# A change to a kernel

A Trainium2 kernel in raw Bass. Each change is traced through the code before it is run; then its result is given, and at the end why.

## The inputs

From the reference program:

~~~python
kernel_name = 'mk_adaln_ffn_d1_seqx_r2_9873a9'
~~~

The reference program's inputs, by name, type and shape:

~~~text
x: float32 [8, 512, 2048]
itok_B_3_7: int32 [8]
L0_cond_A: float32 [8, 2048, 16]
L0_cond_B: float32 [8, 16, 2048]
L0_ffn_weight: float32 [2048, 2048]
L0_ffn_bias: float32 [2048]
L0_ffn_gate_w: float32 [8, 2048]
L0_ffn_in_channel_scale: float32 [8, 2048]
L0_ffn_out_channel_scale: float32 [8, 2048]
~~~

## The kernel

This version passes the check below.

~~~python
from contextlib import ExitStack
import concourse.bass as bass
from concourse import mybir
P = 128
F32 = mybir.dt.float32
F16 = mybir.dt.float16
BF16 = mybir.dt.bfloat16
I32 = mybir.dt.int32
ALU = mybir.AluOpType
ACT = mybir.ActivationFunctionType
AX = mybir.AxisListType
def adaln_ffn(nc, x, ids, lora_a, lora_b, weight, bias, gate_w, ics, ocs, out):
    NB, S, H = x.shape
    NA, O, R = lora_a.shape
    E = gate_w.shape[0]
    C = H // P
    T = S // P
    QW = 512
    Q = O // QW
    CQ = C // Q
    RE = R * E
    BW = R + E
    CT = 32
    PARTS = 3
    K2 = PARTS * PARTS * E
    UN = Q * T
    WT = O // P
    HALF = C // 2
    OSB = 2
    XTB = 4
    assert CQ * CT == P and BW <= CT and XTB == CQ
    assert RE == P and NB * R == P and H == O and Q * CQ == C and CQ == T == 4 and NB == 8
    x_v = x.rearrange("b (t p) h -> b p t h", p=P)
    out_v = out.rearrange("b (t p) h -> b p t h", p=P)
    a_v = lora_a.rearrange("a (p c) r -> a p (c r)", c=C)
    w_v = weight.rearrange("(w p) h -> w p h", p=P)
    gate_v = gate_w.rearrange("e (p c) -> p e c", c=C)
    ics_v = ics.rearrange("e (p c) -> p e c", c=C)
    with ExitStack() as ctx:
        def sb(name, shape, dt):
            return ctx.enter_context(nc.sbuf_tensor(name, shape, dt))
        def ps(name, shape, dt):
            return ctx.enter_context(nc.psum_tensor(name, shape, dt))
        def sem(name):
            return ctx.enter_context(nc.semaphore(name))
        wt = sb("sign_w_T", [P, C, O], F16)
        xb = sb("x_rows", [P, 2, T, H], F32)
        bc = sb("bx_logit_weights", [P, C, NB, BW], F32)
        bcur = sb("bx_logit_weights_now", [P, 2, C, CT], F32)
        asel = sb("a_selected", [P, NB, C, R], F32)
        icss = sb("in_scale_scaled", [P, E, C], F32)
        icsb = sb("in_scale_entry", [P, E * C], F32)
        gate = sb("gate_cols", [P, E, C], F32)
        g = sb("g_parts", [P, 2, 2, C, RE], F16)
        gtmp = sb("g_full", [P, 2, CQ, RE], F32)
        m = sb("m_rows", [P, O], F32)
        xT = sb("x_T", [P, XTB, T, P], F32)
        biasb = sb("bias_rows", [P, O], F32)
        oparts = sb("out_scale_stack", [K2, O], BF16)
        pT = sb("p_T", [P, 2, T, P], F32)
        rT = sb("r_T", [K2, 2, T, P], BF16)
        work = sb("work", [P, (OSB + 2) * QW], F32)
        oscale = work[:, 0:OSB * QW].rearrange("p (n q) -> p n q", n=OSB)
        scaled = work[:, OSB * QW:(OSB + 2) * QW].rearrange("p (n q) -> p n q", n=2)
        sgn = work[:, 0:H].bitcast(F16).rearrange("p (n h) -> p n h", n=2)
        bsel = m
        acols = bc[:].rearrange("p c b w -> p (c b w)")[:, 0:C * P].rearrange("p (c n) -> p c n", c=C)
        ident = sb("ident", [P, P], F32)
        ident16 = sb("ident16", [P, P], F16)
        identb = sb("identb", [P, P], BF16)
        rw = sb("b_to_logits", [P, NB, E], F32)
        ga = sb("gate_a", [P, E], F32)
        diag = sb("batch_diag", [P, NB], F32)
        absmax = sb("absmax", [P, NB + 1], F32)
        allmax = sb("allmax", [P, NB + 1], F32)
        pow2 = sb("pow2", [P, NB + 1], F32)
        upscale = sb("upscale", [P, NB + 1], F32)
        unscale = sb("unscale", [P, NB], F32)
        unow = sb("unscale_now", [P, 2], F32)
        idrow = sb("id_row", [1, NB], I32)
        bxl = sb("bx_logits", [P, T, BW], F32)
        mx = sb("logit_max", [P, T], F32)
        ex = sb("exps", [P, T, E], F32)
        sm = sb("exp_sum", [P, T], F32)
        rs = sb("exp_sum_inv", [P, T], F32)
        rt = sb("routing", [P, T, E], F32)
        rd = sb("routing_rest", [P, T, E], F32)
        rparts = sb("routing_parts", [P, T, PARTS, PARTS, E], BF16)
        pn = sb("p_rows", [P, T, R, E], F32)
        ofull = biasb[0:E, :]
        op16 = [g[0:E, 1, 0].rearrange("p c n -> p (c n)").bitcast(BF16),
                g[0:E, 1, 1].rearrange("p c n -> p (c n)").bitcast(BF16),
                pT[0:E].rearrange("p a t n -> p (a t n)").bitcast(BF16)]
        accs = pn[:].rearrange("p t r e -> p (t r e)")
        fold = sb("tile_fold", [P, BW], F32)
        psM = ps("ps_m", [P, 2, QW], F32)
        psT = ps("ps_x_T", [P, 2, QW], F32)
        psPre = ps("ps_pre", [P, QW], F32)
        psOs = ps("ps_oscale", [P, QW], F32)
        psP = ps("ps_p_T", [P, T, P], F32)
        psS = ps("ps_small", [P, QW], F32)
        psA = psP[:].rearrange("p t n -> p (t n)")
        psB = [psM[:, 0], psM[:, 1], psT[:, 0], psT[:, 1]]
        acc = psS[:, 0:T * BW].rearrange("p (t w) -> p t w", t=T)
        psR = psS[:, QW // 2:QW].bitcast(BF16).rearrange("p (t n) -> p t n", t=T)
        psW = [psPre[:].bitcast(F16).rearrange("p (c n) -> p c n", c=HALF),
               psOs[:].bitcast(F16).rearrange("p (c n) -> p c n", c=HALF)]
        ids_in = sem("ids_in")
        gate_in = sem("gate_in")
        ics_in = sem("ics_in")
        bias_in = sem("bias_in")
        ocs_in = sem("ocs_in")
        a_in = sem("a_in")
        b_in = sem("b_in")
        w_in = [sem(f"w_in{i}") for i in range(4)]
        x_in = [[sem(f"x_in{i}_{q}") for q in range(Q)] for i in range(2)]
        stored = [[sem(f"stored{i}_{q}") for q in range(Q)] for i in range(2)]
        osplit = sem("osplit")
        ostack_in = sem("ostack_in")
        ident_ok = sem("ident_ok")
        opart_ok = sem("opart_ok")
        max_ok = sem("max_ok")
        allmax_ok = sem("allmax_ok")
        acols_ok = sem("acols_ok")
        bcur_zero = sem("bcur_zero")
        fold_ok = sem("fold_ok")
        ga_done = sem("ga_done")
        prep = sem("prep")
        rw_ok = sem("rw_ok")
        scale_ok = sem("scale_ok")
        ics_scaled = sem("ics_scaled")
        icsb_ok = sem("icsb_ok")
        bcmm_done = sem("bcmm_done")
        btr_done = sem("btr_done")
        bt_ok = sem("bt_ok")
        bc_ok = sem("bc_ok")
        sign_ok = sem("sign_ok")
        wtr_done = sem("wtr_done")
        wt_ok = sem("wt_ok")
        bcur_ok = sem("bcur_ok")
        gfull_ok = sem("gfull_ok")
        ghigh_ok = sem("ghigh_ok")
        glow_ok = sem("glow_ok")
        xtr_done = sem("xtr_done")
        xT_ok = sem("xT_ok")
        bx_done = sem("bx_done")
        acc_ok = sem("acc_ok")
        fold_done = sem("fold_done")
        m_done = sem("m_done")
        m_ok = sem("m_ok")
        chain = sem("chain")
        exp_in = sem("exp_in")
        exp_ok = sem("exp_ok")
        rp_ok = sem("rp_ok")
        pr_done = sem("pr_done")
        pT_ok = sem("pT_ok")
        rT_ok = sem("rT_ok")
        pre_done = sem("pre_done")
        os_done = sem("os_done")
        oscale_ok = sem("oscale_ok")
        mul_done = sem("mul_done")
        xbias_ok = sem("xbias_ok")
        out_ok = sem("out_ok")
        block = ctx.enter_context(nc.Block())
        UNITS = [[2 * s, 2 * s + 1] if 2 * s < C else [] for s in range(UN)]
        FOLD = C // 2
        SOFT = FOLD + 1
        PTR = SOFT + 3
        class Step:
            def __init__(self, j, par):
                self.j, self.par = j, par
            def at(self, per, c):
                if isinstance(self.j, int):
                    return per * (2 * self.j + self.par) + c
                return self.j * (2 * per) + (per * self.par + c)
            def half(self, per, c):
                return self.j * per + c
        def steps(eng, body):
            with eng.Fori(0, NB // 2 - 1) as j:
                body(Step(j, 0), True, True)
                body(Step(j, 1), True, True)
            body(Step(NB // 2 - 1, 0), True, False)
            body(Step(NB // 2 - 1, 1), False, False)
        @block.sync
        def _(sp):
            def load_x(b, par, q, who):
                return sp.dma_start(xb[:, par, :, q * QW:(q + 1) * QW],
                                    who[:, :, q * QW:(q + 1) * QW]).then_inc(x_in[par][q], 16)
            sp.dma_start(idrow[:], ids.rearrange("(a b) -> a b", a=1)).then_inc(ids_in, 16)
            sp.dma_start(icss[:], ics_v).then_inc(ics_in, 16)
            for w in range(WT):
                if w == 1:
                    sp.wait_ge(ids_in, 16)
                    for b in range(NB):
                        a = sp.value_load(idrow[0:1, b:b + 1], min_val=0, max_val=NA - 1)
                        sp.dma_start(asel[:, b].rearrange("p c r -> p (c r)"),
                                     a_v[bass.ds(a, 1)].rearrange("a p n -> (a p) n")).then_inc(a_in, 16)
                        sp.dma_start(bsel[b * R:(b + 1) * R, :],
                                     lora_b[bass.ds(a, 1)].rearrange("a r i -> (a r) i")).then_inc(b_in, 16)
                    sp.dma_start(gate[:], gate_v).then_inc(gate_in, 16)
                if w >= 4:
                    sp.wait_ge(sign_ok, w - 3)
                sp.dma_start(xb[:, 1, w % 4, :], w_v[w]).then_inc(w_in[w % 4], 16)
                if w % 4 == 1:
                    load_x(0, 0, w // 4, x_v[0])
                if w == 6:
                    sp.dma_start(ofull, ocs).then_inc(ocs_in, 16)
                if w == 10:
                    sp.wait_ge(opart_ok, 3)
                    for i in range(PARTS):
                        for jj in range(PARTS):
                            row = (i * PARTS + jj) * E
                            sp.dma_start(oparts[row:row + E, :], op16[jj]).then_inc(ostack_in, 16)
                    sp.dma_start(biasb[:], bias.rearrange("(a o) -> a o", a=1).broadcast_to([P, O])).then_inc(bias_in, 16)
            sp.wait_ge(sign_ok, WT)
            for q in range(Q):
                load_x(1, 1, q, x_v[1])
            def body(k, ahead, ahead2):
                b = k.at(1, 0)
                src_out = out_v[b] if isinstance(b, int) else out_v[bass.ds(b, 1)].rearrange("b p t h -> (b p) t h")
                def reload(q):
                    b2 = k.at(1, 2)
                    src = x_v[b2] if isinstance(b2, int) else x_v[bass.ds(b2, 1)].rearrange("b p t h -> (b p) t h")
                    sp.wait_ge(stored[k.par][q], k.half(16, 16))
                    load_x(b2, k.par, q, src)
                for q in range(Q):
                    sp.wait_ge(out_ok, k.at(UN, T * (q + 1)))
                    sp.dma_start(src_out[:, :, q * QW:(q + 1) * QW],
                                 xb[:, k.par, :, q * QW:(q + 1) * QW]).then_inc(stored[k.par][q], 16)
                    if ahead2 and q >= 1:
                        reload(q - 1)
                if ahead2:
                    reload(Q - 1)
            steps(sp, body)
            for par in range(2):
                for q in range(Q):
                    sp.wait_ge(stored[par][q], 16 * (NB // 2))
        @block.gpsimd
        def _(pool):
            nc.gpsimd.memset(ident[:], 0.0).then_inc(ident_ok, 1)
            pool.wait_ge(ident_ok, 1)
            nc.gpsimd.affine_select(out=ident[:], in_=ident[:], compare_op=ALU.not_equal, fill=1.0, base=0,
                                    pattern=[[-1, P]], channel_multiplier=1).then_inc(ident_ok, 1)
            pool.wait_ge(ident_ok, 2)
            nc.gpsimd.tensor_copy(ident16[:], ident[:]).then_inc(ident_ok, 1)
            nc.gpsimd.tensor_copy(identb[:], ident[:]).then_inc(ident_ok, 1)
            nc.gpsimd.memset(bcur[:], 0.0).then_inc(bcur_zero, 1)
            for jj in range(CQ):
                sl = slice(jj * CT, jj * CT + BW)
                if jj == 0:
                    nc.gpsimd.tensor_copy(fold[:], ident[:, sl]).then_inc(fold_ok, 1)
                else:
                    pool.wait_ge(fold_ok, jj)
                    nc.gpsimd.tensor_tensor(fold[:], fold[:], ident[:, sl], ALU.add).then_inc(fold_ok, 1)
            pool.wait_ge(max_ok, 2)
            nc.gpsimd.partition_all_reduce(allmax[:], absmax[:], P, bass.bass_isa.ReduceOp.max).then_inc(allmax_ok, 1)
            pool.wait_ge(scale_ok, 1)
            nc.gpsimd.tensor_tensor(icss[:], icss[:], upscale[:, NB:NB + 1].unsqueeze(2).broadcast_to([P, E, C]),
                                    ALU.mult).then_inc(ics_scaled, 1)
            pool.wait_ge(ics_scaled, 1)
            def scale_for(b, count, before):
                if before is not None:
                    pool.wait_ge(gfull_ok, before)
                u = upscale[:, b:b + 1] if isinstance(b, int) else upscale[:, bass.ds(b, 1)]
                nc.gpsimd.tensor_tensor(icsb[:], icss[:].rearrange("p e c -> p (e c)"), u.broadcast_to([P, E * C]),
                                        ALU.mult).then_inc(icsb_ok, 1)
                pool.wait_ge(icsb_ok, count)
            def g_full(b, par, grp, gate_count):
                a = asel[:, b] if isinstance(b, int) else asel[:, bass.ds(b, 1)].rearrange("p b c r -> p (b c) r")
                a = a[:, grp * CQ:(grp + 1) * CQ, :].unsqueeze(3).broadcast_to([P, CQ, R, E])
                for c in range(CQ):
                    cc = grp * CQ + c
                    i = nc.gpsimd.tensor_tensor(gtmp[:, grp % 2, c].rearrange("p (r e) -> p r e", e=E), a[:, c],
                                                icsb[:, cc:E * C:C].unsqueeze(1).broadcast_to([P, R, E]), ALU.mult)
                i.then_inc(gfull_ok, 1)
            def take_weights(b, par):
                src = bc[:, :, b, :] if isinstance(b, int) else bc[:, :, bass.ds(b, 1), :].rearrange("p c b w -> p c (b w)")
                nc.gpsimd.tensor_copy(bcur[:, par, :, 0:BW], src).then_inc(bcur_ok, 1)
                u = unscale[:, b:b + 1] if isinstance(b, int) else unscale[:, bass.ds(b, 1)]
                nc.gpsimd.tensor_copy(unow[:, par:par + 1], u).then_inc(bcur_ok, 1)
            for b in range(2):
                for grp in range(Q):
                    if b == 1 and grp == 0:
                        pool.wait_ge(ostack_in, 16 * K2 // E)
                    if grp == 0:
                        scale_for(b, b + 1, Q * b if b else None)
                    if 4 * b + grp >= 2:
                        pool.wait_ge(glow_ok, 4 * b + grp - 1)
                    g_full(b, b % 2, grp, None)
                    if 4 * b + grp == 1:
                        pool.wait_ge(bc_ok, 2)
                        take_weights(0, 0)
                        take_weights(1, 1)
            pool.wait_ge(bias_in, 16)
            def body(k, ahead, ahead2):
                if ahead2:
                    pool.wait_ge(bx_done, k.at(Q, Q))
                    pool.wait_ge(m_ok, k.at(Q, Q))
                    take_weights(k.at(1, 2), k.par)
                for s in range(UN):
                    q, t = divmod(s, T)
                    if s == 0:
                        pool.wait_ge(xtr_done, k.at(UN, UN))
                    xs = xb[:, k.par, t, q * QW:(q + 1) * QW]
                    nc.gpsimd.tensor_tensor(xs, xs, biasb[:, q * QW:(q + 1) * QW], ALU.add).then_inc(xbias_ok, 1)
                    if ahead2 and t == 1:
                        pool.wait_ge(glow_ok, k.at(Q, 2 * Q + q - 1))
                        if q == 0:
                            scale_for(k.at(1, 2), k.at(1, 3), k.at(Q, 2 * Q))
                        g_full(k.at(1, 2), k.par, q, None)
            steps(pool, body)
        @block.scalar
        def _(act):
            def g_high(par, grp):
                nc.scalar.activation(g[:, par, 0, grp * CQ:(grp + 1) * CQ, :], gtmp[:, grp % 2], ACT.Copy).then_inc(ghigh_ok, 1)
            def evac_x(u, count, tr, free):
                act.wait_ge(xtr_done, tr)
                if free is not None:
                    act.wait_ge(bx_done, free)
                nc.scalar.activation(xT[:, u % XTB], psT[:, u % 2, :].rearrange("p (t n) -> p t n", t=T), ACT.Copy).then_inc(xT_ok, 1)
            def evac_m(par, q, count, used):
                act.wait_ge(m_done, count)
                if used is not None:
                    act.wait_ge(pre_done, used)
                nc.scalar.activation(m[:, q * QW:(q + 1) * QW], psM[:, q % 2, :], ACT.Copy, scale=unow[:, par:par + 1]).then_inc(m_ok, 1)
            def exps(count):
                act.wait_ge(exp_in, count)
                nc.scalar.activation(ex[:], ex[:], ACT.Exp).then_inc(exp_ok, 1)
            def evac_r(par, count, used):
                act.wait_ge(pr_done, count)
                if used is not None:
                    act.wait_ge(os_done, used)
                nc.scalar.activation(rT[:, par], psR[0:K2], ACT.Copy).then_inc(rT_ok, 1)
            for w in range(WT):
                act.wait_ge(w_in[w % 4], 16 * (w // 4 + 1))
                if w >= 2:
                    act.wait_ge(wtr_done, 2 * (w - 1))
                nc.scalar.activation(sgn[:, w % 2, :], xb[:, 1, w % 4, :], ACT.Sign).then_inc(sign_ok, 1)
                if 3 <= w < 7 or w >= 8 and w < 12:
                    n = w - 3 if w < 7 else w - 4
                    act.wait_ge(gfull_ok, n + 1)
                    g_high(n // 4, n % 4)
                if w >= 3:
                    for u in range(3) if w == 3 else [w - 1]:
                        evac_x(u, None, u + 1, u // CQ if u >= XTB else None)
                if w >= 8 and w % 4 == 0:
                    if w == 8:
                        act.wait_ge(btr_done, Q)
                        act.wait_ge(bcur_ok, 4)
                    q = w // 4 - 2
                    evac_m(0, q, q + 1, None)
            evac_x(C - 1, None, C, Q - 1)
            evac_m(0, Q - 2, Q - 1, None)
            exps(1)
            evac_r(0, 1, None)
            evac_m(0, Q - 1, Q, None)
            def body(k, ahead, ahead2):
                for s in range(UN):
                    q, t = divmod(s, T)
                    act.wait_ge(os_done, k.at(UN, s + 1))
                    act.wait_ge(mul_done, k.at(UN, s + 1))
                    nc.scalar.activation(oscale[:, s % OSB, :], psOs[:], ACT.Copy).then_inc(oscale_ok, 1)
                    if ahead:
                        for u in UNITS[s]:
                            evac_x(u, None, k.at(C, C + u + 1), k.at(Q, Q + u // CQ))
                    if ahead2 and t == 2:
                        act.wait_ge(gfull_ok, k.at(Q, 2 * Q + q + 1))
                        if q == 0:
                            act.wait_ge(m_done, k.at(Q, Q))
                        g_high(k.par, q)
                    if ahead:
                        if s == SOFT:
                            exps(k.at(1, 2))
                        if s == PTR:
                            evac_r(1 - k.par, k.at(1, 2), k.at(UN, 1))
                        if t == 3:
                            evac_m(1 - k.par, q, k.at(Q, Q + q + 1), k.at(UN, s + 1))
            steps(act, body)
        @block.vector
        def _(dve):
            V = nc.vector
            def split_oscale():
                dve.wait_ge(ocs_in, 16)
                V.tensor_copy(op16[0], ofull).then_inc(opart_ok, 1)
                dve.wait_ge(opart_ok, 1)
                V.tensor_tensor(ofull, ofull, op16[0], ALU.subtract).then_inc(osplit, 1)
                dve.wait_ge(osplit, 1)
                V.tensor_copy(op16[1], ofull).then_inc(opart_ok, 1)
                dve.wait_ge(opart_ok, 2)
                V.tensor_tensor(op16[2], ofull, op16[1], ALU.subtract).then_inc(opart_ok, 1)
            def evac_w(w):
                for half in range(2):
                    dve.wait_ge(wtr_done, 2 * w + half + 1)
                    V.tensor_copy(wt[:, half * HALF:(half + 1) * HALF, w * P:(w + 1) * P], psW[half]).then_inc(wt_ok, 1)
            dve.wait_ge(ics_in, 16)
            V.tensor_reduce(absmax[:, NB:NB + 1], icss[:].rearrange("p e c -> p (e c)"), AX.X, ALU.max,
                            apply_absolute_value=True).then_inc(max_ok, 1)
            dve.wait_ge(a_in, 16 * NB)
            V.tensor_copy(acols.rearrange("p c (b r) -> p b c r", b=NB), asel[:]).then_inc(acols_ok, 1)
            V.tensor_reduce(absmax[:, 0:NB], asel[:].rearrange("p b c r -> p b (c r)"), AX.X, ALU.max,
                            apply_absolute_value=True).then_inc(max_ok, 1)
            dve.wait_ge(ident_ok, 4)
            V.tensor_reduce(diag[:], ident[:].rearrange("p (b r) -> p b r", r=R), AX.X, ALU.add).then_inc(prep, 1)
            dve.wait_ge(allmax_ok, 1)
            V.tensor_scalar(allmax[:], allmax[:], 2.0 ** -100, None, ALU.max).then_inc(prep, 1)
            dve.wait_ge(prep, 2)
            V.tensor_scalar(pow2[:].bitcast(I32), allmax[:].bitcast(I32), 0x7F800000, None,
                            ALU.bitwise_and).then_inc(prep, 1)
            dve.wait_ge(prep, 3)
            V.reciprocal(upscale[:], pow2[:]).then_inc(prep, 1)
            V.tensor_scalar(unscale[:], pow2[:, 0:NB], pow2[:, NB:NB + 1], 2.0 ** -13, ALU.mult, ALU.mult).then_inc(prep, 1)
            dve.wait_ge(prep, 4)
            V.tensor_scalar(upscale[:, 0:NB], upscale[:, 0:NB], 2.0 ** 7, None, ALU.mult).then_inc(prep, 1)
            V.tensor_scalar(upscale[:, NB:NB + 1], upscale[:, NB:NB + 1], 2.0 ** 6, None, ALU.mult).then_inc(scale_ok, 1)
            evac_w(0)
            dve.wait_ge(ga_done, 1)
            for n in range(Q):
                dve.wait_ge(btr_done, n + 1)
                V.tensor_copy(bc[:, n * CQ:(n + 1) * CQ, :, 0:R],
                              psB[n].rearrange("p (c b r) -> p c b r", c=CQ, b=NB)).then_inc(bt_ok, 1)
            V.tensor_copy(ga[:], psP[:, 0, 0:E]).then_inc(prep, 1)
            dve.wait_ge(prep, 7)
            V.tensor_tensor(rw[:], ga[:].unsqueeze(1).broadcast_to([P, NB, E]),
                            diag[:].unsqueeze(2).broadcast_to([P, NB, E]), ALU.mult).then_inc(rw_ok, 1)
            evac_w(1)
            for n in range(2):
                dve.wait_ge(bcmm_done, n + 1)
                V.tensor_copy(bc[:, n * HALF:(n + 1) * HALF, :, R:BW],
                              psM[:, n, :].rearrange("p (c b e) -> p c b e", c=HALF, b=NB)).then_inc(bc_ok, 1)
            def g_low(par, grp, count):
                dve.wait_ge(ghigh_ok, count)
                sl = slice(grp * CQ, (grp + 1) * CQ)
                V.tensor_tensor(g[:, par, 1, sl, :], gtmp[:, grp % 2], g[:, par, 0, sl, :], ALU.subtract).then_inc(glow_ok, 1)
            CH = 9
            def evac_acc(b, first):
                dve.wait_ge(bx_done, b(Q, Q))
                if not first:
                    dve.wait_ge(pr_done, b(1, 0))
                V.tensor_copy(accs, psA).then_inc(acc_ok, 1)
            def softmax(b, part):
                def link(i, c):
                    i.then_inc(chain, 1)
                    dve.wait_ge(chain, b(CH, c))
                if part == 0:
                    dve.wait_ge(fold_done, b(1, 1))
                    link(V.tensor_copy(bxl[:], acc), 1)
                    link(V.tensor_reduce(mx[:], bxl[:, :, R:BW], AX.X, ALU.max), 2)
                    V.tensor_tensor(ex[:], bxl[:, :, R:BW], mx[:].unsqueeze(2).broadcast_to([P, T, E]),
                                    ALU.subtract).then_inc(exp_in, 1)
                if part == 1:
                    dve.wait_ge(exp_ok, b(1, 1))
                    link(V.tensor_reduce(sm[:], ex[:], AX.X, ALU.add), 3)
                    link(V.reciprocal(rs[:], sm[:]), 4)
                    link(V.tensor_tensor(rt[:], ex[:], rs[:].unsqueeze(2).broadcast_to([P, T, E]), ALU.mult), 5)
                    V.tensor_tensor(pn[:], bxl[:, :, 0:R].unsqueeze(3).broadcast_to([P, T, R, E]),
                                    rt[:].unsqueeze(2).broadcast_to([P, T, R, E]), ALU.mult).then_inc(rp_ok, 1)
                if part == 2:
                    for i in range(PARTS):
                        src = rt if i == 0 else rd
                        for jj in range(PARTS):
                            ins = V.tensor_copy(rparts[:, :, i, jj, :], src[:])
                            if i == PARTS - 1:
                                if jj == PARTS - 1:
                                    ins.then_inc(rp_ok, 1)
                            elif jj == 0:
                                ins.then_inc(chain, 1)
                        if i < PARTS - 1:
                            dve.wait_ge(chain, b(CH, 6 + 2 * i))
                            link(V.tensor_tensor(rd[:], src[:], rparts[:, :, i, 0, :], ALU.subtract), 7 + 2 * i)
            def evac_p(par, count, used):
                dve.wait_ge(pr_done, count)
                if used is not None:
                    dve.wait_ge(pre_done, used)
                V.tensor_copy(pT[:, par], psP[:]).then_inc(pT_ok, 1)
            for w in range(2, WT):
                evac_w(w)
                if w == 5:
                    split_oscale()
                if 3 <= w < 7 or w >= 8 and w < 12:
                    n = w - 3 if w < 7 else w - 4
                    g_low(n // 4, n % 4, n + 1)
            fixed = lambda per, c: c
            evac_acc(fixed, True)
            softmax(fixed, 0)
            softmax(fixed, 1)
            softmax(fixed, 2)
            evac_p(0, 1, None)
            def body(k, ahead, ahead2):
                for s in range(UN):
                    q, t = divmod(s, T)
                    n = s % 2
                    if ahead and s == FOLD:
                        evac_acc(lambda per, c: k.at(per, per + c), False)
                    dve.wait_ge(pre_done, k.at(UN, s + 1))
                    dve.wait_ge(oscale_ok, k.at(UN, s + 1))
                    V.tensor_tensor(scaled[:, n], psPre[:], oscale[:, s % OSB], ALU.mult).then_inc(mul_done, 1)
                    dve.wait_ge(mul_done, k.at(UN, s + 3))
                    dve.wait_ge(xbias_ok, k.at(UN, s + 1))
                    xs = xb[:, k.par, t, q * QW:(q + 1) * QW]
                    V.tensor_tensor(xs, xs, scaled[:, n], ALU.add).then_inc(out_ok, 1)
                    if ahead2 and t == 3:
                        g_low(k.par, q, k.at(Q, 2 * Q + q + 1))
                    if ahead:
                        nxt = lambda per, c: k.at(per, per + c)
                        if SOFT <= s < SOFT + 3:
                            softmax(nxt, s - SOFT)
                        if s == PTR:
                            evac_p(1 - k.par, k.at(1, 2), k.at(UN, 1))
            for i in range(OSB):
                V.memset(mx[:, i:i + 1], 0.0).then_inc(mul_done, 1)
            steps(dve, body)
        @block.tensor
        def _(pe):
            mm = nc.tensor.matmul
            def transpose_x(u, par, loaded, free):
                if loaded is not None:
                    pe.wait_ge(x_in[par][u // CQ], loaded)
                if free is not None:
                    pe.wait_ge(xT_ok, free)
                for t in range(T):
                    i = nc.tensor.transpose(psT[:, u % 2, t * P:(t + 1) * P], xb[:, par, t, u * P:(u + 1) * P],
                                            ident[:])
                i.then_inc(xtr_done, 1)
            def product_x(grp, par, ready):
                pe.wait_ge(xT_ok, ready)
                for jj in range(CQ):
                    i = mm(psA[jj * CT:(jj + 1) * CT, :], bcur[:, par, grp * CQ + jj, :],
                           xT[:, jj].rearrange("p t n -> p (t n)"), start=(grp == 0), stop=(grp == Q - 1))
                i.then_inc(bx_done, 1)
            def fold_tiles(ready, free):
                if free is not None:
                    pe.wait_ge(rT_ok, free)
                pe.wait_ge(acc_ok, ready)
                for t in range(T):
                    i = mm(acc[:, t, :], accs[:, t * P:(t + 1) * P], fold[:], start=True, stop=True)
                i.then_inc(fold_done, 1)
            def product_m(q, t, par, free):
                if t == 0 and free is not None:
                    pe.wait_ge(m_ok, free)
                for c in range(t * CQ, (t + 1) * CQ):
                    for part in range(2):
                        i = mm(psM[:, q % 2, :], g[:, par, part, c, :], wt[:, c, q * QW:(q + 1) * QW],
                               start=(c == 0 and part == 0), stop=(c == C - 1 and part == 1))
                if t == T - 1:
                    i.then_inc(m_done, 1)
            def transpose_pr(ready):
                pe.wait_ge(rp_ok, ready)
                for t in range(T):
                    nc.tensor.transpose(psP[:, t, :], pn[:, t].rearrange("p r e -> p (r e)"), ident[:])
                for t in range(T):
                    i = nc.tensor.transpose(psR[0:K2, t, :], rparts[:, t].rearrange("p i j e -> p (i j e)"), identb[:])
                i.then_inc(pr_done, 1)
            def transpose_w(w):
                pe.wait_ge(sign_ok, w + 1)
                for half in range(2):
                    if w >= 1:
                        pe.wait_ge(wt_ok, 2 * (w - 1) + half + 1)
                    for c in range(HALF):
                        i = nc.tensor.transpose(psW[half][:, c, :],
                                                sgn[:, w % 2, half * HALF + c:H:C], ident16[:])
                    i.then_inc(wtr_done, 1)
            pe.wait_ge(ident_ok, 4)
            transpose_w(0)
            pe.wait_ge(gate_in, 16)
            pe.wait_ge(acols_ok, 1)
            for c in range(C):
                i = mm(psP[:, 0, 0:E], acols[:, c, :], gate[:, :, c], start=(c == 0), stop=(c == C - 1))
            i.then_inc(ga_done, 1)
            pe.wait_ge(b_in, 16 * NB)
            for c in range(C):
                i = nc.tensor.transpose(psB[c // CQ][:, (c % CQ) * P:(c % CQ + 1) * P], bsel[:, c * P:(c + 1) * P],
                                        ident[:])
                if c % CQ == CQ - 1:
                    i.then_inc(btr_done, 1)
            transpose_w(1)
            pe.wait_ge(rw_ok, 1)
            pe.wait_ge(bt_ok, Q)
            for c in range(C):
                i = mm(psM[:, c // HALF, (c % HALF) * NB * E:(c % HALF + 1) * NB * E], bsel[:, c * P:(c + 1) * P],
                       rw[:].rearrange("p b e -> p (b e)"), start=True, stop=True)
                if c % HALF == HALF - 1:
                    i.then_inc(bcmm_done, 1)
            transpose_w(2)
            transpose_x(0, 0, 16, None)
            transpose_x(1, 0, None, None)
            for w in range(3, WT + 4):
                if w <= WT:
                    u = w - 1
                    transpose_x(u, 0, 16 if u % CQ == 0 else None, u - 1)
                if w < WT:
                    transpose_w(w)
                if w >= 4:
                    q, t = divmod(w - 4, T)
                    if t == 0:
                        pe.wait_ge(wt_ok, 2 * w)
                        if q == 0:
                            pe.wait_ge(bc_ok, 2)
                    if q == 0:
                        pe.wait_ge(glow_ok, t + 1)
                    if w == WT + 3:
                        transpose_pr(2)
                    product_m(q, t, 0, q - 1 if q >= 2 else None)
                if w <= WT and w % CQ == 0:
                    if w == CQ:
                        pe.wait_ge(bcur_ok, 2)
                        pe.wait_ge(fold_ok, CQ)
                    product_x(w // CQ - 1, 0, w)
                if w == WT + 1:
                    fold_tiles(1, None)
            def body(k, ahead, ahead2):
                for s in range(UN):
                    q, t = divmod(s, T)
                    sl = slice(q * QW, (q + 1) * QW)
                    if s == 0:
                        pe.wait_ge(pT_ok, k.at(1, 1))
                    if t == 0:
                        pe.wait_ge(m_ok, k.at(Q, q + 1))
                    pe.wait_ge(mul_done, k.at(UN, s + 2))
                    mm(psPre[:], pT[:, k.par, t, :], m[:, sl], start=True, stop=True).then_inc(pre_done, 1)
                    if s == 0:
                        pe.wait_ge(rT_ok, k.at(1, 1))
                    mm(psOs[:], rT[:, k.par, t, :], oparts[:, sl], start=True, stop=True).then_inc(os_done, 1)
                    if ahead:
                        for u in UNITS[s]:
                            transpose_x(u, 1 - k.par,
                                        k.half(16, 16 + 16 * k.par) if u % CQ == 0 else None,
                                        k.at(C, C + u - 1))
                        if s == 0:
                            pe.wait_ge(glow_ok, k.at(Q, 2 * Q))
                            pe.wait_ge(bcur_ok, k.at(2, 4))
                        if s == FOLD:
                            fold_tiles(k.at(1, 2), None)
                        product_m(q, t, 1 - k.par, k.at(Q, Q + q - 1))
                        for u in UNITS[s]:
                            if u % CQ == CQ - 1:
                                product_x(u // CQ, 1 - k.par, k.at(C, C + u + 1))
                        if s == PTR:
                            transpose_pr(k.at(2, 4))
            pe.wait_ge(ostack_in, 16 * K2 // E)
            steps(pe, body)
_INS = ['x', 'itok_B_3_7', 'L0_cond_A', 'L0_cond_B', 'L0_ffn_weight', 'L0_ffn_bias', 'L0_ffn_gate_w',
        'L0_ffn_in_channel_scale', 'L0_ffn_out_channel_scale']
def kernel(**inputs):
    import numpy as _np
    import concourse.bacc as _bacc
    from concourse import mybir as _mybir
    from concourse.bass_utils import run_bass_kernel_spmd as _run
    nc = _bacc.Bacc("TRN2", target_bir_lowering=False, num_devices=1, dynamic_dma_scratch_size=1024)
    arrays, args = {}, []
    for name in _INS:
        a = _np.ascontiguousarray(inputs[name])
        arrays[f"in_{name}_dram"] = a
        args.append(nc.dram_tensor(f"in_{name}_dram", a.shape, _mybir.dt.from_np(a.dtype), kind="ExternalInput").ap())
    shape = inputs['x'].shape
    args.append(nc.dram_tensor("out_0_dram", shape, _mybir.dt.float32, kind="ExternalOutput").ap())
    adaln_ffn(nc, *args)
    r = _run(nc, [arrays], core_ids=[0])
    return r.results[0]["out_0_dram"]
~~~

## The check

Each version is built for the chip and then run in the instruction-level simulator with its race detector on. The run must end, and the outputs must be finite and agree with the reference within bounds. A version can fail by a data race, a semaphore race, a deadlock, NaN or inf, wrong values, a read of memory that it has not written, or a refusal by the build. The simulator fills memory that was never written with NaN and refuses most reads of bytes that still belong to an earlier tile.

## Change 1, to the kernel above

~~~diff
--- before.py
+++ after.py
@@ -78,6 +78,16 @@
         unscale = sb("unscale", [P, NB], F32)
         unow = sb("unscale_now", [P, 2], F32)
         idrow = sb("id_row", [1, NB], I32)
+        number = sb("number", [1, NB], I32)
+        numberf = sb("number_f", [1, NB], F32)
+        idf = sb("id_f", [1, NB], F32)
+        key = sb("key", [1, NB], F32)
+        pairs = sb("pairs", [1, 3, NB, NB], F32)
+        rank = sb("rank", [1, NB], F32)
+        sortedf = sb("sorted_f", [1, 2, NB], F32)
+        order = sb("order", [1, NB], I32)
+        adapter = sb("adapter", [1, NB], I32)
+        isnew = sb("is_new", [1, NB], I32)
         bxl = sb("bx_logits", [P, T, BW], F32)
         mx = sb("logit_max", [P, T], F32)
         ex = sb("exps", [P, T, E], F32)
@@ -106,6 +116,9 @@
         psW = [psPre[:].bitcast(F16).rearrange("p (c n) -> p c n", c=HALF),
                psOs[:].bitcast(F16).rearrange("p (c n) -> p c n", c=HALF)]
         ids_in = sem("ids_in")
+        number_ok = sem("number_ok")
+        sort_step = sem("sort_step")
+        order_ok = sem("order_ok")
         gate_in = sem("gate_in")
         ics_in = sem("ics_in")
         bias_in = sem("bias_in")
@@ -183,16 +196,20 @@
             body(Step(NB // 2 - 1, 1), False, False)
         @block.sync
         def _(sp):
-            def load_x(b, par, q, who):
-                return sp.dma_start(xb[:, par, :, q * QW:(q + 1) * QW],
-                                    who[:, :, q * QW:(q + 1) * QW]).then_inc(x_in[par][q], 16)
+            def entry(dram, k):
+                at = order[0:1, k:k + 1] if isinstance(k, int) else order[0:1, bass.ds(k, 1)]
+                b = sp.value_load(at, min_val=0, max_val=NB - 1)
+                return dram[bass.ds(b, 1)].rearrange("b p t h -> (b p) t h")
+            def load_x(src, par, q):
+                sp.dma_start(xb[:, par, :, q * QW:(q + 1) * QW],
+                             src[:, :, q * QW:(q + 1) * QW]).then_inc(x_in[par][q], 16)
             sp.dma_start(idrow[:], ids.rearrange("(a b) -> a b", a=1)).then_inc(ids_in, 16)
             sp.dma_start(icss[:], ics_v).then_inc(ics_in, 16)
             for w in range(WT):
                 if w == 1:
-                    sp.wait_ge(ids_in, 16)
+                    sp.wait_ge(order_ok, 3)
                     for b in range(NB):
-                        a = sp.value_load(idrow[0:1, b:b + 1], min_val=0, max_val=NA - 1)
+                        a = sp.value_load(adapter[0:1, b:b + 1], min_val=0, max_val=NA - 1)
                         sp.dma_start(asel[:, b].rearrange("p c r -> p (c r)"),
                                      a_v[bass.ds(a, 1)].rearrange("a p n -> (a p) n")).then_inc(a_in, 16)
                         sp.dma_start(bsel[b * R:(b + 1) * R, :],
@@ -201,8 +218,10 @@
                 if w >= 4:
                     sp.wait_ge(sign_ok, w - 3)
                 sp.dma_start(xb[:, 1, w % 4, :], w_v[w]).then_inc(w_in[w % 4], 16)
+                if w == 1:
+                    first = entry(x_v, 0)
                 if w % 4 == 1:
-                    load_x(0, 0, w // 4, x_v[0])
+                    load_x(first, 0, w // 4)
                 if w == 6:
                     sp.dma_start(ofull, ocs).then_inc(ocs_in, 16)
                 if w == 10:
@@ -213,19 +232,18 @@
                             sp.dma_start(oparts[row:row + E, :], op16[jj]).then_inc(ostack_in, 16)
                     sp.dma_start(biasb[:], bias.rearrange("(a o) -> a o", a=1).broadcast_to([P, O])).then_inc(bias_in, 16)
             sp.wait_ge(sign_ok, WT)
+            second = entry(x_v, 1)
             for q in range(Q):
-                load_x(1, 1, q, x_v[1])
+                load_x(second, 1, q)
             def body(k, ahead, ahead2):
-                b = k.at(1, 0)
-                src_out = out_v[b] if isinstance(b, int) else out_v[bass.ds(b, 1)].rearrange("b p t h -> (b p) t h")
+                here = entry(out_v, k.at(1, 0))
+                after = entry(x_v, k.at(1, 2)) if ahead2 else None
                 def reload(q):
-                    b2 = k.at(1, 2)
-                    src = x_v[b2] if isinstance(b2, int) else x_v[bass.ds(b2, 1)].rearrange("b p t h -> (b p) t h")
                     sp.wait_ge(stored[k.par][q], k.half(16, 16))
-                    load_x(b2, k.par, q, src)
+                    load_x(after, k.par, q)
                 for q in range(Q):
                     sp.wait_ge(out_ok, k.at(UN, T * (q + 1)))
-                    sp.dma_start(src_out[:, :, q * QW:(q + 1) * QW],
+                    sp.dma_start(here[:, :, q * QW:(q + 1) * QW],
                                  xb[:, k.par, :, q * QW:(q + 1) * QW]).then_inc(stored[k.par][q], 16)
                     if ahead2 and q >= 1:
                         reload(q - 1)
@@ -244,6 +262,7 @@
             pool.wait_ge(ident_ok, 2)
             nc.gpsimd.tensor_copy(ident16[:], ident[:]).then_inc(ident_ok, 1)
             nc.gpsimd.tensor_copy(identb[:], ident[:]).then_inc(ident_ok, 1)
+            nc.gpsimd.iota(number[:], pattern=[[1, NB]], base=0, channel_multiplier=0).then_inc(number_ok, 1)
             nc.gpsimd.memset(bcur[:], 0.0).then_inc(bcur_zero, 1)
             for jj in range(CQ):
                 sl = slice(jj * CT, jj * CT + BW)
@@ -293,16 +312,15 @@
                         take_weights(1, 1)
             pool.wait_ge(bias_in, 16)
             def body(k, ahead, ahead2):
-                if ahead2:
-                    pool.wait_ge(bx_done, k.at(Q, Q))
-                    pool.wait_ge(m_ok, k.at(Q, Q))
-                    take_weights(k.at(1, 2), k.par)
                 for s in range(UN):
                     q, t = divmod(s, T)
                     if s == 0:
                         pool.wait_ge(xtr_done, k.at(UN, UN))
                     xs = xb[:, k.par, t, q * QW:(q + 1) * QW]
                     nc.gpsimd.tensor_tensor(xs, xs, biasb[:, q * QW:(q + 1) * QW], ALU.add).then_inc(xbias_ok, 1)
+                    if ahead2 and s == 2:
+                        pool.wait_ge(oscale_ok, k.at(UN, 1))
+                        take_weights(k.at(1, 2), k.par)
                     if ahead2 and t == 1:
                         pool.wait_ge(glow_ok, k.at(Q, 2 * Q + q - 1))
                         if q == 0:
@@ -318,11 +336,8 @@
                 if free is not None:
                     act.wait_ge(bx_done, free)
                 nc.scalar.activation(xT[:, u % XTB], psT[:, u % 2, :].rearrange("p (t n) -> p t n", t=T), ACT.Copy).then_inc(xT_ok, 1)
-            def evac_m(par, q, count, used):
-                act.wait_ge(m_done, count)
-                if used is not None:
-                    act.wait_ge(pre_done, used)
-                nc.scalar.activation(m[:, q * QW:(q + 1) * QW], psM[:, q % 2, :], ACT.Copy, scale=unow[:, par:par + 1]).then_inc(m_ok, 1)
+            def evac_m(par, q):
+                return nc.scalar.activation(m[:, q * QW:(q + 1) * QW], psM[:, q % 2, :], ACT.Copy, scale=unow[:, par:par + 1])
             def exps(count):
                 act.wait_ge(exp_in, count)
                 nc.scalar.activation(ex[:], ex[:], ACT.Exp).then_inc(exp_ok, 1)
@@ -348,13 +363,20 @@
                         act.wait_ge(btr_done, Q)
                         act.wait_ge(bcur_ok, 4)
                     q = w // 4 - 2
-                    evac_m(0, q, q + 1, None)
+                    act.wait_ge(m_done, q + 1)
+                    evac_m(0, q).then_inc(m_ok, 1)
             evac_x(C - 1, None, C, Q - 1)
-            evac_m(0, Q - 2, Q - 1, None)
+            act.wait_ge(m_done, Q - 1)
+            evac_m(0, Q - 2).then_inc(m_ok, 1)
             exps(1)
             evac_r(0, 1, None)
-            evac_m(0, Q - 1, Q, None)
+            act.wait_ge(m_done, Q)
+            evac_m(0, Q - 1).then_inc(m_ok, 1)
             def body(k, ahead, ahead2):
+                if ahead:
+                    k1 = k.at(1, 1)
+                    at = isnew[0:1, k1:k1 + 1] if isinstance(k1, int) else isnew[0:1, bass.ds(k1, 1)]
+                    new = act.value_load(at, min_val=0, max_val=1)
                 for s in range(UN):
                     q, t = divmod(s, T)
                     act.wait_ge(os_done, k.at(UN, s + 1))
@@ -365,8 +387,6 @@
                             evac_x(u, None, k.at(C, C + u + 1), k.at(Q, Q + u // CQ))
                     if ahead2 and t == 2:
                         act.wait_ge(gfull_ok, k.at(Q, 2 * Q + q + 1))
-                        if q == 0:
-                            act.wait_ge(m_done, k.at(Q, Q))
                         g_high(k.par, q)
                     if ahead:
                         if s == SOFT:
@@ -374,11 +394,41 @@
                         if s == PTR:
                             evac_r(1 - k.par, k.at(1, 2), k.at(UN, 1))
                         if t == 3:
-                            evac_m(1 - k.par, q, k.at(Q, Q + q + 1), k.at(UN, s + 1))
+                            with act.If(new == 1):
+                                act.wait_ge(pre_done, k.at(UN, s + 1))
+                                evac_m(1 - k.par, q)
+            act.wait_ge(order_ok, 3)
             steps(act, body)
         @block.vector
         def _(dve):
             V = nc.vector
+            def sort_entries():
+                steps_done = [0]
+                def link(i):
+                    steps_done[0] += 1
+                    i.then_inc(sort_step, 1)
+                    dve.wait_ge(sort_step, steps_done[0])
+                def along(a):
+                    return a.unsqueeze(1).broadcast_to([1, NB, NB])
+                def across(a):
+                    return a.unsqueeze(2).broadcast_to([1, NB, NB])
+                dve.wait_ge(number_ok, 1)
+                dve.wait_ge(ids_in, 16)
+                V.tensor_copy(idf[:], idrow[:])
+                link(V.tensor_copy(numberf[:], number[:]))
+                link(V.scalar_tensor_tensor(out=key[:], in0=idf[:], scalar=float(NB), in1=numberf[:],
+                                            op0=ALU.mult, op1=ALU.add))
+                link(V.tensor_tensor(pairs[:, 0], along(key[:]), across(key[:]), ALU.is_lt))
+                link(V.tensor_reduce(rank[:], pairs[:, 0], AX.X, ALU.add))
+                link(V.tensor_tensor(pairs[:, 0], along(rank[:]), across(numberf[:]), ALU.is_equal))
+                V.tensor_tensor(pairs[:, 1], pairs[:, 0], along(numberf[:]), ALU.mult)
+                link(V.tensor_tensor(pairs[:, 2], pairs[:, 0], along(idf[:]), ALU.mult))
+                link(V.tensor_reduce(sortedf[:], pairs[:, 1:3], AX.X, ALU.add))
+                V.tensor_copy(order[:], sortedf[:, 0]).then_inc(order_ok, 1)
+                V.tensor_copy(adapter[:], sortedf[:, 1]).then_inc(order_ok, 1)
+                V.tensor_tensor(isnew[:, 1:NB], sortedf[:, 1, 1:NB], sortedf[:, 1, 0:NB - 1],
+                                ALU.not_equal).then_inc(order_ok, 1)
+            sort_entries()
             def split_oscale():
                 dve.wait_ge(ocs_in, 16)
                 V.tensor_copy(op16[0], ofull).then_inc(opart_ok, 1)
@@ -534,14 +584,14 @@
                 for t in range(T):
                     i = mm(acc[:, t, :], accs[:, t * P:(t + 1) * P], fold[:], start=True, stop=True)
                 i.then_inc(fold_done, 1)
-            def product_m(q, t, par, free):
+            def product_m(q, t, par, free, tell=True):
                 if t == 0 and free is not None:
                     pe.wait_ge(m_ok, free)
                 for c in range(t * CQ, (t + 1) * CQ):
                     for part in range(2):
                         i = mm(psM[:, q % 2, :], g[:, par, part, c, :], wt[:, c, q * QW:(q + 1) * QW],
                                start=(c == 0 and part == 0), stop=(c == C - 1 and part == 1))
-                if t == T - 1:
+                if t == T - 1 and tell:
                     i.then_inc(m_done, 1)
             def transpose_pr(ready):
                 pe.wait_ge(rp_ok, ready)
@@ -608,34 +658,46 @@
                 if w == WT + 1:
                     fold_tiles(1, None)
             def body(k, ahead, ahead2):
-                for s in range(UN):
-                    q, t = divmod(s, T)
-                    sl = slice(q * QW, (q + 1) * QW)
-                    if s == 0:
-                        pe.wait_ge(pT_ok, k.at(1, 1))
-                    if t == 0:
-                        pe.wait_ge(m_ok, k.at(Q, q + 1))
-                    pe.wait_ge(mul_done, k.at(UN, s + 2))
-                    mm(psPre[:], pT[:, k.par, t, :], m[:, sl], start=True, stop=True).then_inc(pre_done, 1)
-                    if s == 0:
-                        pe.wait_ge(rT_ok, k.at(1, 1))
-                    mm(psOs[:], rT[:, k.par, t, :], oparts[:, sl], start=True, stop=True).then_inc(os_done, 1)
-                    if ahead:
-                        for u in UNITS[s]:
-                            transpose_x(u, 1 - k.par,
-                                        k.half(16, 16 + 16 * k.par) if u % CQ == 0 else None,
-                                        k.at(C, C + u - 1))
+                def slots(make_m):
+                    for s in range(UN):
+                        q, t = divmod(s, T)
+                        sl = slice(q * QW, (q + 1) * QW)
+                        if ahead:
+                            for u in UNITS[s]:
+                                transpose_x(u, 1 - k.par,
+                                            k.half(16, 16 + 16 * k.par) if u % CQ == 0 else None,
+                                            k.at(C, C + u - 1))
+                            if s == FOLD:
+                                fold_tiles(k.at(1, 2), None)
+                            if make_m:
+                                if s == 0:
+                                    pe.wait_ge(glow_ok, k.at(Q, 2 * Q))
+                                product_m(q, t, 1 - k.par, None, False)
+                            for u in UNITS[s]:
+                                if u == CQ - 1:
+                                    pe.wait_ge(bcur_ok, k.at(2, 4))
+                                if u % CQ == CQ - 1:
+                                    product_x(u // CQ, 1 - k.par, k.at(C, C + u + 1))
                         if s == 0:
-                            pe.wait_ge(glow_ok, k.at(Q, 2 * Q))
-                            pe.wait_ge(bcur_ok, k.at(2, 4))
-                        if s == FOLD:
-                            fold_tiles(k.at(1, 2), None)
-                        product_m(q, t, 1 - k.par, k.at(Q, Q + q - 1))
-                        for u in UNITS[s]:
-                            if u % CQ == CQ - 1:
-                                product_x(u // CQ, 1 - k.par, k.at(C, C + u + 1))
-                        if s == PTR:
+                            pe.wait_ge(pT_ok, k.at(1, 1))
+                            pe.wait_ge(rT_ok, k.at(1, 1))
+                        pe.wait_ge(mul_done, k.at(UN, s + 2))
+                        mm(psPre[:], pT[:, k.par, t, :], m[:, sl], start=True, stop=True).then_inc(pre_done, 1)
+                        mm(psOs[:], rT[:, k.par, t, :], oparts[:, sl], start=True, stop=True).then_inc(os_done, 1)
+                        if ahead and s == PTR:
                             transpose_pr(k.at(2, 4))
+                if ahead:
+                    k1 = k.at(1, 1)
+                    at = isnew[0:1, k1:k1 + 1] if isinstance(k1, int) else isnew[0:1, bass.ds(k1, 1)]
+                    new = pe.value_load(at, min_val=0, max_val=1)
+                    with pe.If(new == 1):
+                        slots(True)
+                    with pe.Else():
+                        slots(False)
+                else:
+                    slots(False)
+            pe.wait_ge(m_ok, Q)
+            pe.wait_ge(order_ok, 3)
             pe.wait_ge(ostack_in, 16 * K2 // E)
             steps(pe, body)
 _INS = ['x', 'itok_B_3_7', 'L0_cond_A', 'L0_cond_B', 'L0_ffn_weight', 'L0_ffn_bias', 'L0_ffn_gate_w',
~~~

### Trace

1. Hunks in order.
 - Buffers: ten one-row tensors (`number`, `pairs`, `order`, `adapter`, `isnew` and others).
 - Semaphores: `number_ok`, `sort_step`, `order_ok`.
 - SP: batch entries are read through `order` by `entry`, adapters through `adapter`; `load_x` takes a source.
 - Pool: an `iota` is added; `take_weights` moves from the step head to s == 2, behind `oscale_ok`.
 - ACT: `evac_m` loses its `m_done` wait and its `m_ok` increment in the body and sits under `act.If(new == 1)`; the `m_done` wait before `g_high` is gone.
 - DVE: `sort_entries` is added at the front.
 - PE: `product_m` gains `tell`; the body becomes `slots`, run under If/Else, with the order inside a slot changed: transposes, fold, `product_m`, `product_x`, and only then `psPre` and `psOs`.

2. Sizes. `psW` reshapes 512 fp32 into HALF x 128 fp16, so HALF = 8, C = 16, H = O = 2048, Q = 4, WT = 16, T = 4, UN = 16. `RE == P` and `NB * R == P` give R = 16, E = 8, BW = 24, K2 = 72.

3. Space, in bytes per partition.
 - `wt` 65536, `xb` 65536, `bc` 12288, `bcur` 4096, `asel` 8192, `icss`/`icsb`/`gate` 1536: 157184.
 - `g` 16384, `gtmp` 4096, `m` 8192, `xT` 8192, `biasb` 8192, `oparts` 4096, `pT` 4096, `rT` 2048, `work` 8192: 220672.
 - Identities 1024, small prep tensors 536, softmax tensors 1392, `pn` 2048, `fold` 96: 225768.
 - New tensors: nine or so rows of 32 to 64 plus `pairs` 768, 1088 in all: 226856.
 - 224 KiB is 229376; less the 1024 scratch, 228352. About 1.5 KB remains, and rounding rows to 32 bytes costs some 200. It fits.

4. Does the sort give a permutation? `key` = id * 8 + number is unique. `pairs[0][i][j]` = key[j] < key[i], and its sum is the rank of i. Then rank[j] == i selects the entry for place i; multiplied by number and id, the row sums give `order` and sorted ids. Each dependent operation follows a `link`. `idf` is issued before the linked copy of `number` on the strict FIFO DVE. Values are small and exact in fp32. `isnew[0]` is never written, but readers use k+1 from 1 to 7. Readers wait `order_ok` 3, the total of its increments. Nothing wrong here.

5. Does `m` stay ordered without `m_ok`? ACT writes m[q] at s = 4q+3 after `pre_done` 16k+4q+4, so the PE's reads of that quarter are over. For q = 3 the write follows oscale 15; the PE reads it at s = 12 of the next step after mul 11, which needed oscale 11 of that step, later on the same FIFO. For q = 0, the wait for mul 15 needs oscale 15, later than the write at s = 3. Ordered.

6. psM reuse: quarter q+2 starts at s = 4q+8; at s = 4q+7 the PE waited for mul 4q+6, hence oscale 4q+6, after the evacuation at 4q+3. Also `product_m` precedes `psPre` in its slot, so `pre_done` covers it. Ordered.

7. `take_weights` at s = 2 of step k waits `oscale_ok` 16k+1, which follows `os_done` 16k+1 and thus every PE `product_x` of step k-1, and follows ACT's last read of `unow[k.par]`. Counts: prologue 4, plus 2 per step; batch k+1 is there at 4+2k, equal to `k.at(2, 4)`. The PE waits for it at u == 3, before ACT's first `evac_m` at s = 3. Fine.

8. `g_high` without the `m_done` wait: at s = 2 ACT has passed `os_done` 16k+3, later in PE order than step k-1's products that read `g[k.par]`. Closed by `act.wait_ge(os_done, k.at(UN, s + 1))`.

9. Now the new order in a PE slot against ACT. ACT's slot is unchanged up to `evac_x`:
 `act.wait_ge(os_done, k.at(UN, s + 1))`, the `mul_done` wait, the oscale copy, and then `evac_x` for `UNITS[s]`, which increments `xT_ok`. UNITS[0] = [0, 1], UNITS[1] = [2, 3].
 Prologue count of `xT_ok`: w = 3 gives u = 0, 1, 2; w = 4..15 gives 3..14; then u = 15. Total 16. `os_done` is 0.

10. Step 0 (k = 0), slot 0. PE transposes u = 0 (waits `xT_ok` 15) and u = 1 (16): met. With `make_m` or not, no `product_x` is due (u = 0, 1). Then `psPre` with `mul_done` 2, met by the two memsets, and `psOs` raises `os_done` to 1. ACT passes slot 0, copies oscale, evacuates u = 0 and 1: `xT_ok` = 18.

11. Step 0, slot 1. PE transposes u = 2 (waits 17) and u = 3 (waits 18): met, `xtr_done` 20. `product_m` in slot 1 has no wait. Then u == 3: `bcur_ok` 4 is met, and `product_x(0, 1, k.at(C, C + 4))` does `pe.wait_ge(xT_ok, 20)`. The value is 18. Only `evac_x(2)` and `evac_x(3)` can bring it to 20.
 ACT in slot 1 stands before them at `act.wait_ge(os_done, 2)`. The second `os_done` increment is on slot 1's `mm(psOs...)`, which now comes after `product_x` in the PE's stream. The PE cannot reach it.

12. Could something else break the cycle? `xT_ok` is raised only in `evac_x`, `os_done` only by the `psOs` matmul. The If and the Else branch run the same `product_x`, so neither value of `new` escapes. In the old body `psOs` of the slot was issued before `product_x`, so ACT could evacuate both units; the move closes the cycle. It is independent of data and schedule.

13. Does anything fail sooner? The prologue's PE, ACT and DVE counts are unchanged: `m_ok` reaches 4 for the PE's new wait, and `order_ok` reaches 3 with inputs only from `ids_in` and `number_ok`. SP waits for order before loading adapters, no cycle. The ordinary `value_load` on `act` and `pe` is of the form SP uses; whether the build limits it there the Trainium skill does not say.

14. Weighing. The buffers fit, the sort is sound, and the dropped semaphores are covered by FIFO chains. The PE/ACT cycle at slot 1 of the first step is certain: PE waits `xT_ok` 20 at 18, ACT waits `os_done` 2 at 1. Pool, DVE and SP then stall behind them. The forecast is a deadlock, with a small residue for a build refusal over the register-driven branches.

Verdict before the run: it deadlocks (chance of passing: 2 in 100).

### Result

The version deadlocked.

~~~text
DeadlockException: Deadlock detected!
simulate(): machine quiescent with 21 timeline(s) still parked — deadlock:
  Core 0: ACT waits for PE, PE waits for ACT.
  The program has branches, so an instruction said to be still to come may never run.
  Core 0: ACT is stuck at I-1156 (EventSemaphore, just before kernel.py:384): os_done (Sem171) is 1 and must be >= 2. PE I-3234 (Matmult, kernel.py:686) adds 1 on each pass of its loop, and PE is stuck in that loop at I-3619; 111 more instructions would add to it.
  Core 0: PE is stuck at I-3619 (Matmult, kernel.py:577): xT_ok (Sem157) is 18 and must be >= 20. ACT I-1147 (Activation, kernel.py:338) adds 1 on each pass of its loop, and ACT is stuck in that loop at I-1156; 47 more instructions would add to it.
  Core 0: DVE is stuck at I-1924 (EventSemaphore, just before kernel.py:546): pre_done (Sem170) is 1 and must be >= 2. PE I-3233 (Matmult, kernel.py:685) adds 1 on each pass of its loop, and PE is stuck in that loop at I-3619; 111 more instructions would add to it.
  Core 0: SP is stuck at I-5024 (FusedRegOps, just before kernel.py:246): out_ok (Sem175) is 1 and must be >= 4. DVE I-1920 (Tensor
~~~

## Trying a fix

Step 11 found it. At slot 1 of step 0 the PE waits in `product_x` for xT_ok 20 and holds 18, while ACT waits for os_done 2 and holds 1, ahead of `evac_x`. The increment sits on `psOs`, later in the PE's slot. Only `product_x` must follow `psOs`; `product_m` must stay before `psPre`, whose `pre_done` now covers it.

~~~diff
--- before.py
+++ after.py
@@ -674,9 +674,4 @@
                                     pe.wait_ge(glow_ok, k.at(Q, 2 * Q))
                                 product_m(q, t, 1 - k.par, None, False)
-                            for u in UNITS[s]:
-                                if u == CQ - 1:
-                                    pe.wait_ge(bcur_ok, k.at(2, 4))
-                                if u % CQ == CQ - 1:
-                                    product_x(u // CQ, 1 - k.par, k.at(C, C + u + 1))
                         if s == 0:
                             pe.wait_ge(pT_ok, k.at(1, 1))
@@ -685,4 +680,10 @@
                         mm(psPre[:], pT[:, k.par, t, :], m[:, sl], start=True, stop=True).then_inc(pre_done, 1)
                         mm(psOs[:], rT[:, k.par, t, :], oparts[:, sl], start=True, stop=True).then_inc(os_done, 1)
+                        if ahead:
+                            for u in UNITS[s]:
+                                if u == CQ - 1:
+                                    pe.wait_ge(bcur_ok, k.at(2, 4))
+                                if u % CQ == CQ - 1:
+                                    product_x(u // CQ, 1 - k.par, k.at(C, C + u + 1))
                         if ahead and s == PTR:
                             transpose_pr(k.at(2, 4))
~~~

With `psOs` issued first, os_done 2 lets ACT run `evac_x(2)` and `evac_x(3)`, so xT_ok reaches 20; slots 3, 5 and 7 follow the same pattern. The `bcur_ok` wait stays in slot 1, before the first `evac_m` at slot 3, and `product_x(3)` in slot 7 still precedes the fold in slot 8. The remaining risk is a race that the deadlock hid, around `m`, `psM` or `unow`, whose direct semaphores the change dropped; the recounted chains cover them. Chance of passing: 85 in 100.

The patched version passed the check.

The run confirms the cure in the simulator; the patched version was not run on a chip. No wait or increment is added: `product_x` returns behind `psOs`, and that part of the change's new slot order is all that is given up. "Only `product_x` must follow `psOs`" is too strong: by the code, moving `evac_x` ahead of ACT's `os_done` wait would also open the cycle, which no run tested alone. That `product_m` "must stay before `psPre`" is too strong as well: ACT also waits for the slot's `os_done` before `evac_m`, so by the code any place ahead of `psOs` would keep that read of `psM` ordered; no run tested this either.

## Why change 1 failed

The deciding rule comes from the code: each engine passes its waits in stream order, only `evac_x` raises `xT_ok`, and only the `psOs` matmul raises `os_done`. Before the change, `psOs` of the slot stood ahead of `product_x`, which kept ACT free to evacuate. A chip would hang too; the Trainium skill's page "Debugging Trainium Hangs" lists unsatisfiable semaphore waits as a cause.

The trace in hindsight. The forecast was right, and steps 11 and 12 decided it. The result settles the doubt left in step 13: the build accepted the `value_load` calls and branches on ACT and PE, since the program reached the simulator. The patched version keeps the sort, the space total, the later `take_weights` and the dropped `m_ok` and `m_done` waits, so under this check they did not fail.

To carry over. When work is reordered inside one engine's slot, replay the first slots of both engines: for each wait, check that the increment it needs does not sit, in the partner's stream, behind a wait on something this engine issues later.
